# A change to a kernel

A Trainium2 kernel in raw Bass. Each change is traced through the code before it is run; then its result is given, and at the end why.

## The inputs

From the reference program:

~~~python
kernel_name = 'mk_xattn_seq_d1_seqx_r2_7c8501'
~~~

The reference program's inputs, by name, type and shape:

~~~text
x: float32 [8, 512, 1024]
ctx_2048: float32 [8, 512, 1024]
mask_Bx1x2048_bf1: bool [8, 1, 1024]
L0_xattn_Wq: float32 [512, 512]
L0_xattn_bq: float32 [512]
L0_xattn_Wk: float32 [512, 512]
L0_xattn_bk: float32 [512]
L0_xattn_Wv: float32 [512, 512]
L0_xattn_bv: float32 [512]
~~~

## The kernel

This version passes the check below. Parts that the changes do not touch are left out, as marked.

~~~python
from contextlib import ExitStack
import concourse.bass as bass
from concourse import mybir
F32 = mybir.dt.float32
F32R = mybir.dt.float32r
U8 = mybir.dt.uint8
ALU = mybir.AluOpType
ACT = mybir.ActivationFunctionType
AX_X = mybir.AxisListType.X
AX_XY = mybir.AxisListType.XY
P = 128
EPS = 1e-5
MASKED = 2.0 ** 127
def wait(eng, sem, value):
    if isinstance(value, int) and value <= 0:
        return
    eng.wait_ge(sem, value)
def settled_wait(eng, sem, value):
    wait(eng, sem, value)
    if not isinstance(value, int):
        eng.nop(nofuse=True)
class Maxima:
    HD = 32
    GH = P // HD
    QH = 512
    MASK_ROW, MAX_ROW, ROWS = 3 * HD, 3 * HD + 1, 3 * HD + 3
    JOBS = 8
    SUM_PAIR, TURN_PAIR = 0, 1
    def __init__(self, nc, ctx, T, scratch):
        GH = self.GH
        self.KT = T // P
        self.scratch = scratch
        def sb(name, shape, dt):
            return ctx.enter_context(nc.sbuf_tensor(name, shape, dt))
        def psum(name, shape):
            return ctx.enter_context(nc.psum_tensor(name, shape, F32))
        def sem(name):
            return ctx.enter_context(nc.semaphore(name))
        self.q_sb = sb("q_sb", [P, GH, T], F32R)
        self.k_sb = sb("k_sb", [P, GH, T], F32R)
        self.negmax = sb("negmax", [P, 2, self.KT], F32)
        self.negmax_rows = sb("negmax_rows", [self.KT, 2, P], F32R)
        self.ones = sb("ones", [P, self.HD], F32)
        self.ident = sb("ident", [P, P], F32)
        self.qk_max = psum("qk_max", [P, 2, 2, self.QH])
        self.pv = psum("pv", [P, self.QH])
        self.ones_done = sem("ones_done")
        self.ident_in = sem("ident_in")
        self.qk_in = [sem(f"qk_in{i}") for i in range(GH)]
        self.maxrow_in = [sem(f"maxrow_in{i}") for i in range(GH)]
        self.max_ready = sem("max_ready")
        self.max_taken = sem("max_taken")
        self.turned = sem("turned")
        self.rows_hi = sem("rows_hi")
        self.rows_done = sem("rows_done")
        self.score_ready = sem("score_ready")
        self.pv_taken = sem("pv_taken")
    def constants(self, pool):
        pool.memset(self.k_sb[self.MASK_ROW:self.ROWS, :, :].bitcast(F32), 1.0).then_inc(self.ones_done, 1)
        pool.wait_ge(self.ones_done, 1)
        pool.memset(self.q_sb[self.MASK_ROW:self.ROWS, :, :].bitcast(F32), 1.0).then_inc(self.ones_done, 1)
        pool.wait_ge(self.ones_done, 2)
        pool.memset(self.ones[:, :], 1.0).then_inc(self.ones_done, 1)
    def load_qk(self, sp, g, j):
        GH, HD = self.GH, self.HD
        q_hi, q_lo, k_hi, k_lo, v_t, mask_f, mask_b = self.scratch
        gg, s = g + j // GH, j % GH
        rows = bass.ds(gg * P + s * HD, HD)
        wait(sp, self.score_ready, 2 * self.JOBS * (4 * g + j - GH + 1))
        for part, (q_src, k_src) in enumerate(((q_hi, k_hi), (q_hi, k_lo), (q_lo, k_hi))):
            at = slice(part * HD, (part + 1) * HD)
            sp.dma_start(self.q_sb[at, s, :].bitcast(F32), q_src[rows, :]).then_inc(self.qk_in[s], 16)
            sp.dma_start(self.k_sb[at, s, :].bitcast(F32), k_src[rows, :]).then_inc(self.qk_in[s], 16)
        sp.dma_start(self.k_sb[self.MASK_ROW:self.MASK_ROW + 1, s, :].bitcast(F32),
                     mask_b[bass.ds(gg, 1), :]).then_inc(self.qk_in[s], 16)
    def load_maxrow(self, sp, g, j):
        s = j % self.GH
        sp.wait_ge(self.rows_done, 4 * g + j + 1)
        for n in range(2):
            sp.dma_start(self.q_sb[self.MAX_ROW + n:self.MAX_ROW + n + 1, s, :].bitcast(F32).rearrange(
                             "a (t q) -> a t q", q=P),
                         self.negmax_rows[:, n, :].bitcast(F32)
                         ).then_inc(self.maxrow_in[s], 16)
    def max_job(self, pe, g, j, n):
        s, head = j % self.GH, 4 * g + j
        if n == 0:
            pe.wait_ge(self.qk_in[s], 7 * 16 * (g + j // self.GH + 1))
        wait(pe, self.max_taken, self.JOBS * head + n - 1)
        for half in range(2):
            cols = slice(half * self.QH, (half + 1) * self.QH)
            mm = pe.matmul(self.qk_max[:, (n + 1) % 2, half, :], self.q_sb[0:self.MAX_ROW, s, n * P:(n + 1) * P],
                           self.k_sb[0:self.MAX_ROW, s, cols], start=True, stop=True)
        mm.then_inc(self.max_ready, 1)
    def turn(self, pe, g, j, jobs):
        pe.wait_ge(self.max_taken, jobs)
        pe.transpose(self.qk_max[0:self.KT, self.TURN_PAIR, 0, 0:P], self.negmax[:, j % 2, :],
                     self.ident[:, :]).then_inc(self.turned, 1)
    def take_max(self, dve, g, j, n):
        head = 4 * g + j
        dve.wait_ge(self.max_ready, self.JOBS * head + n + 1)
        if n == 0:
            wait(dve, self.turned, head - 1)
        dve.tensor_reduce(self.negmax[:, j % 2, n:n + 1], self.qk_max[:, (n + 1) % 2, :, :], AX_XY, ALU.max,
                          negate=True).then_inc(self.max_taken, 1)
    def take_rows(self, dve, g, j):
        head = 4 * g + j
        turned = self.qk_max[0:self.KT, self.TURN_PAIR, 0, 0:P]
        dve.wait_ge(self.turned, head + 1)
        if j:
            dve.wait_ge(self.maxrow_in[j - 1], 32 * (g + 1))
        dve.tensor_copy(self.negmax_rows[:, 0, :], turned).then_inc(self.rows_hi, 1)
        dve.wait_ge(self.rows_hi, head + 1)
        dve.tensor_tensor(self.negmax_rows[:, 1, :], turned, self.negmax_rows[:, 0, :].bitcast(F32),
                          ALU.subtract).then_inc(self.rows_done, 1)
TILES_PER_GROUP = 64
def bank_of(i):
    return 1 if i == TILES_PER_GROUP - 1 else i % 3
def before_in_bank(i):
    at = i - 1
    while bank_of(at % TILES_PER_GROUP) != bank_of(i):
        at -= 1
    return at
def project(nc, x, kv, mask, wqT, bq, wkT, bk, wvT, bv, ident_in, scratch, norm_ab, mx):
    B, C, T = x.shape
    CT = C // P
    TT = T // P
    HALF = 512
    NH = T // HALF
    HD = 32
    HEADS = C // HD
    BANKS = 3
    TILES = CT * NH
    TPB = 2 * TILES + TT
    MAX0, TURN0, ROWS0, MAX1 = 2, 11, 11, 12
    assert TPB % BANKS == 0 and CT == 4 and NH == 2
    q_hi, q_lo, k_hi, k_lo, v_t, mask_f, mask_b = scratch
    with ExitStack() as ctx:
        def sb(name, shape, dt):
            return ctx.enter_context(nc.sbuf_tensor(name, shape, dt))
        def sem(name):
            return ctx.enter_context(nc.semaphore(name))
# ... lines 142 to 167 left out
        ps = [ctx.enter_context(nc.psum_tensor(f"proj{i}", [P, HALF], F32)) for i in range(BANKS)]
# ... lines 169 to 197 left out
        def _(sp):
            def load_w(j, w):
                sp.dma_start(w_raw[j], w.rearrange("(c p) o -> p c o", p=P)).then_inc(w_in[j], 16)
            def load_x(b, r):
                wait(sp, lo_done, 8 * b - 3 + r)
                sp.dma_start(raw[:, r, :], channels(x, b, r)).then_inc(raw_in[r], 16)
            def load_kv(b, r):
                settled_wait(sp, lo_done, 8 * b + 1 + r)
                sp.wait_ge(xm_done, 4 * b + 1 + r)
                sp.dma_start(raw[:, r, :], channels(kv, b, r)).then_inc(raw_in[r], 16)
            def channels(src, b, r):
                if isinstance(b, int):
# ... lines 210 to 221 left out
            def store(b, n, o):
                sp.wait_ge(evac_done, TPB * b + TILES * n + 2 * o + 2)
                rows = bass.ds(b * C + o * P, P)
                hi, lo = ((q_hi, q_lo), (k_hi, k_lo))[n]
                sp.dma_start(hi[rows, :], out_hi[:, o % 2, :].bitcast(F32)).then_inc(stored[o % 2], 16)
                sp.dma_start(lo[rows, :], out_lo[:, o % 2, :].bitcast(F32)).then_inc(stored[o % 2], 16)
            def store_v(b, part):
                sp.wait_ge(evac_done, TPB * b + 2 * TILES + (part + 1) * TT // 2)
                tiles = slice(part * TT // 2, (part + 1) * TT // 2)
                for g in range(CT):
                    sp.dma_start(v_t[bass.ds(b * C + g * P, P), :].rearrange(
                                     "p (h t d) -> p h t d", h=4, d=HD)[:, :, tiles, :],
                                 v_sb[:, 4 * g:4 * g + 4, tiles, :]).then_inc(v_stored, 16)
            load_mask(0)
            load_w(0, wqT)
            for r in range(CT):
                load_x(0, r)
            sp.dma_start(bqk[:, 0, :], bq).then_inc(consts_in, 16)
            sp.dma_start(bqk[:, 1, :], bk).then_inc(consts_in, 16)
            sp.dma_start(bv_sb[:, :], bv.rearrange("(a o) -> a o", a=1).broadcast_to([P, C])).then_inc(consts_in, 16)
            load_w(1, wkT)
            load_w(2, wvT)
            sp.dma_start(mx.ident[:, :], ident_in).then_inc(mx.ident_in, 16)
            def body(b, first=False, last=False):
                if last:
                    for s in stored:
                        sp.wait_ge(s, 4 * 32)
                    sp.wait_ge(mask_stored, B * CT * 32)
                    mx.load_qk(sp, 0, 0)
                for o in range(CT):
                    if first and o < 2:
                        load_kv(b, 2 * o)
                        load_kv(b, 2 * o + 1)
                    if first and o == 2:
                        store_masks(0)
                    if not last and o == 2:
                        load_mask(b + 1)
                    if not last and o == 3:
                        for r in range(CT):
                            load_x(b + 1, r)
                    store(b, 0, o)
                    if last and o < 2:
                        mx.load_qk(sp, 0, o + 1)
                for o in range(CT):
                    if not last and o == 3:
                        store_masks(b + 1)
                    store(b, 1, o)
                if last:
                    mx.load_maxrow(sp, 0, 0)
                else:
                    for r in range(CT):
                        load_kv(b + 1, r)
                for part in range(2):
                    store_v(b, part)
# ... lines 276 to 281 left out
        def _(pool):
            mx.constants(pool)
        @block.scalar
        def _(act):
            def weight_hi(j):
                act.wait_ge(w_in[j], 16)
                act.activation(w_hi[:, j, :, :], w_raw[j], ACT.Copy).then_inc(w_hi_done, 1)
            def part_hi(b, first, r):
                wait(act, mm_done, TPB * b - TPB + TILES if first == 0 else TPB * b)
                act.wait_ge(raw_in[r], 32 * b + (16 if first == 0 else 32))
                act.activation(in_hi[:, first + r, :], raw[:, r, :], ACT.Copy).then_inc(hi_done, 1)
            def square(b, r):
                act.wait_ge(xm_done, 4 * b + r + 1)
                if r == 0:
                    wait(act, stat_done, 2 * b)
                act.activation(xm[:, :], xm[:, :], ACT.Square, accum_out=sq4[:, r:r + 1]).then_inc(sq_done, 1)
            def evacuate_hi(b, n, i):
                o, half = i // NH, i % NH
                t = TILES * n + i
                act.wait_ge(mm_done, TPB * b + t + 1)
                if half == 0:
                    wait(act, stored[o % 2], 32 * (4 * b + 2 * n + o // 2))
                act.activation(out_hi[:, o % 2, half * HALF:(half + 1) * HALF], ps[t % BANKS][:, :],
                               ACT.Identity, bias=bqk[:, n, o:o + 1]).then_inc(outhi_done, 1)
            weight_hi(0)
            for r in range(CT):
                part_hi(0, 0, r)
            act.wait_ge(consts_in, 48)
            def body(b, first=False, last=False):
                for i in range(TILES):
                    evacuate_hi(b, 0, i)
                    if first and 1 <= i <= CT:
                        square(0, i - 1)
                    if first and i == CT - 1:
                        weight_hi(1)
                    if first and i in (CT, CT + 1):
                        part_hi(0, 4, 2 * (i - CT))
                        part_hi(0, 4, 2 * (i - CT) + 1)
                    if not first and i < CT:
                        part_hi(b, 4, i)
                for i in range(TILES):
                    evacuate_hi(b, 1, i)
                    if first and i == CT:
                        weight_hi(2)
                    if not last and i < CT:
                        part_hi(b + 1, 0, i)
                if last:
                    act.wait_ge(chain, 5)
                    act.activation(mean2[:, :], var[:, :], ACT.Sqrt).then_inc(root, 1)
                else:
                    for r in range(CT):
                        square(b + 1, r)
            over_batches(act, body)
        @block.vector
        def _(dve):
            def weight_lo(j):
                dve.wait_ge(w_hi_done, j + 1)
                dve.tensor_tensor(w_lo[:, j, :, :], w_raw[j], w_hi[:, j, :, :].bitcast(F32),
                                  ALU.subtract).then_inc(w_lo_done, 1)
            def take_mask(b):
                settled_wait(dve, mask_in, 16 * b + 16)
# ... lines 343 to 346 left out
                dve.tensor_scalar(mask_row, mask_sb[mx.MASK_ROW:mx.MASK_ROW + 1, :], MASKED, -MASKED, ALU.mult,
                                  ALU.add).then_inc(maskrow_done, 1)
                dve.tensor_reduce(nval[:, bass.ds(b, 1)], mask_sb[:, :], AX_X, ALU.add).then_inc(nval_done, 1)
            def part_lo(b, first, r):
                dve.wait_ge(hi_done, 8 * b + first + r + 1)
                wait(dve, mm_done, TPB * b - TPB + TILES if first == 0 else TPB * b)
                dve.tensor_tensor(in_lo[:, first + r, :], raw[:, r, :], in_hi[:, first + r, :].bitcast(F32),
                                  ALU.subtract).then_inc(lo_done, 1)
            def times_mask(b, r):
                settled_wait(dve, sq_done, 4 * b + r)
# ... lines 357 to 359 left out
                dve.tensor_tensor_reduce(xm[:, :], raw[:, r, :], mask_sb[:, :], 1.0, 0.0, ALU.mult,
                                         ALU.add, sum4[:, r:r + 1]).then_inc(xm_done, 1)
            def keep_sums(b):
                dve.wait_ge(xm_done, 4 * b + 4)
# ... lines 364 to 366 left out
            def evacuate_lo(b, n, i):
                o, half = i // NH, i % NH
                t = TILES * n + i
                dve.wait_ge(outhi_done, 2 * TILES * b + t + 1)
                if half == 0:
                    wait(dve, stored[o % 2], 32 * (4 * b + 2 * n + o // 2))
                cols = slice(half * HALF, (half + 1) * HALF)
                dve.scalar_tensor_tensor(out_lo[:, o % 2, cols], ps[t % BANKS][:, :], bqk[:, n, o:o + 1],
                                         out_hi[:, o % 2, cols].bitcast(F32), ALU.add,
                                         ALU.subtract).then_inc(evac_done, 1)
            def evacuate_v(b, i):
                t = 2 * TILES + i
                settled_wait(dve, mm_done, TPB * b + t + 1)
                wait(dve, v_stored, 32 * CT * b)
                dve.tensor_tensor(v_sb[:, :, i, :], ps[t % BANKS][:, :].rearrange("p (h d) -> p h d", d=HD),
                                  bv_sb[:, :].rearrange("p (h d) -> p h d", d=HD),
                                  ALU.add).then_inc(evac_done, 1)
            def norm():
                dve.wait_ge(stat_done, 2 * B)
# ... lines 386 to 389 left out
                def grouped(t):
                    return t[:, :].rearrange("p (b c) -> p b c", c=CT)
# ... lines 392 to 395 left out
                dve.wait_ge(chain, 4)
                dve.tensor_tensor(sqs[:, :], var[:, :], mean2[:, :], ALU.subtract).then_inc(root, 1)
                dve.wait_ge(root, 1)
                dve.tensor_scalar(var[:, :], sqs[:, :], 0.0, EPS, ALU.max, ALU.add).then_inc(chain, 1)
                dve.wait_ge(root, 2)
                dve.reciprocal(norm_ab[:, 0, :], mean2[:, :]).then_inc(chain, 1)
                dve.wait_ge(chain, 6)
                dve.scalar_tensor_tensor(norm_ab[:, 1, :], mean[:, :], -1.0, norm_ab[:, 0, :], ALU.mult,
                                         ALU.mult).then_inc(chain, 1)
                dve.wait_ge(chain, 7)
            def first_heads(t):
                if MAX0 <= t < MAX0 + mx.KT:
                    mx.take_max(dve, 0, 0, t - MAX0)
                if t == ROWS0:
                    mx.take_rows(dve, 0, 0)
                if MAX1 <= t < MAX1 + mx.KT:
                    mx.take_max(dve, 0, 1, t - MAX1)
            dve.wait_ge(mx.ones_done, 1)
            take_mask(0)
            weight_lo(0)
            for r in range(CT):
                part_lo(0, 0, r)
            dve.wait_ge(consts_in, 48)
            def body(b, first=False, last=False):
                for i in range(TILES):
                    evacuate_lo(b, 0, i)
                    if first and i < CT:
                        times_mask(0, i)
                    if first and i == CT - 1:
                        weight_lo(1)
                    if first and i in (CT, CT + 1):
                        part_lo(0, 4, 2 * (i - CT))
                        part_lo(0, 4, 2 * (i - CT) + 1)
                    if not first and i < CT:
                        part_lo(b, 4, i)
                    if last:
                        first_heads(i)
                if first:
                    keep_sums(0)
                for i in range(TILES):
                    evacuate_lo(b, 1, i)
                    if first and i == CT + 2:
                        weight_lo(2)
                    if not last and i < CT:
                        part_lo(b + 1, 0, i)
                    if not last and i == CT:
                        take_mask(b + 1)
                    if last:
                        first_heads(TILES + i)
                for i in range(TT):
                    evacuate_v(b, i)
                    if not last and i < CT:
                        times_mask(b + 1, i)
                    if not last and i == CT:
                        keep_sums(b + 1)
                    if last:
                        first_heads(2 * TILES + i)
                    if last and i == CT:
                        norm()
            over_batches(dve, body)
        @block.tensor
        def _(pe):
            def products(b, t, pairs):
                wait(pe, evac_done, TPB * b + t - BANKS + 1)
                for n, (lhsT, rhs) in enumerate(pairs):
                    mm = pe.matmul(ps[t % BANKS][:, :], lhsT, rhs, start=(n == 0), stop=(n == len(pairs) - 1))
                mm.then_inc(mm_done, 1)
            def parts(a_hi, a_lo, b_hi, b_lo):
                return [(a_hi, b_hi), (a_hi, b_lo), (a_lo, b_hi)]
            def first_heads(t):
                if t == MAX0:
                    pe.wait_ge(mx.ones_done, 3)
                if MAX0 <= t < MAX0 + mx.KT:
                    mx.max_job(pe, 0, 0, t - MAX0)
                if t == TURN0:
                    pe.wait_ge(mx.ident_in, 16)
                    mx.turn(pe, 0, 0, mx.JOBS)
                if MAX1 <= t < MAX1 + mx.KT:
                    if t == MAX1:
                        pe.wait_ge(mx.rows_done, 1)
                    mx.max_job(pe, 0, 1, t - MAX1)
            def body(b, first=False, last=False):
                for n in range(2):
                    if first:
                        pe.wait_ge(w_lo_done, n + 1)
                    pe.wait_ge(lo_done, 8 * b + 4 + 4 * n)
                    for i in range(TILES):
                        out = slice((i // NH) * P, (i // NH + 1) * P)
                        cols = slice((i % NH) * HALF, (i % NH + 1) * HALF)
                        pairs = []
                        for c in range(CT):
                            pairs += parts(w_hi[:, n, c, out], w_lo[:, n, c, out],
                                           in_hi[:, 4 * n + c, cols], in_lo[:, 4 * n + c, cols])
                        products(b, TILES * n + i, pairs)
                        if last:
                            first_heads(TILES * n + i)
                if first:
                    pe.wait_ge(w_lo_done, 3)
                for i in range(TT):
                    rows = slice(i * P, (i + 1) * P)
                    pairs = []
                    for c in range(CT):
                        pairs += parts(in_hi[:, 4 + c, rows], in_lo[:, 4 + c, rows],
                                       w_hi[:, 2, c, :], w_lo[:, 2, c, :])
                    products(b, 2 * TILES + i, pairs)
                    if last:
                        first_heads(2 * TILES + i)
            over_batches(pe, body)
def attend(nc, x, out, scratch, sum_rows, recip_rows, norm_ab, mx):
    B, C, T = x.shape
    HD, GH, QH, JOBS, ROWS = mx.HD, mx.GH, mx.QH, mx.JOBS, mx.ROWS
    NG = B * C // P
    KT = T // P
    TILES = ((0, 1, 2), (3, 4, 5), (6, 7))
    PHASES = len(TILES)
    SCALE = float(HD) ** -0.5
# ... lines 512 to 515 left out
    with ExitStack() as ctx:
        def sb(name, shape, dt):
            return ctx.enter_context(nc.sbuf_tensor(name, shape, dt))
        def psum(name, shape):
            return ctx.enter_context(nc.psum_tensor(name, shape, F32))
        def sem(name):
            return ctx.enter_context(nc.semaphore(name))
# ... lines 523 to 535 left out
        recip = sb("recip", [P, T], F32)
        sum_sb = sb("sum_sb", [P, T], F32)
        sum_c = sb("sum_c", [P, GH, T // P], F32)
        recip_mask = sb("recip_mask", [P, 2, GH, T // P], F32)
        recip_m = sb("recip_m", [P, GH, T // P], F32)
        ab = sb("ab", [P, 2], F32)
        score = psum("score", [P, 3, QH])
        q_sb, k_sb, qk_max, pv, ones = mx.q_sb, mx.k_sb, mx.qk_max, mx.pv, mx.ones
        max_taken, score_ready, pv_taken, maxrow_in = mx.max_taken, mx.score_ready, mx.pv_taken, mx.maxrow_in
        v_in = [sem(f"v_in{i}") for i in range(GH)]
        probs_ready = sem("probs_ready")
        vsq_ready = sem("vsq_ready")
        pv_done = sem("pv_done")
# ... lines 549 to 561 left out
        recip_in = sem("recip_in")
        scaled = sem("scaled")
        meansq_done = sem("meansq_done")
        var_done = sem("var_done")
        relu_done = sem("relu_done")
        std_done = sem("std_done")
        x_in = sem("x_in")
        ab_done = sem("ab_done")
        xn_done = sem("xn_done")
        prod_done = sem("prod_done")
        out_done = sem("out_done")
        out_stored = sem("out_stored")
        block = ctx.enter_context(nc.Block())
        LAST = NG - 1
        LATE = 2
        HEADS = GH * NG
        def over_groups(eng, body):
            for g in range(3):
                body(g)
            with eng.Fori(3, LAST) as g:
                body(g)
            body(LAST)
        def is_last(g):
            return isinstance(g, int) and g == LAST
        def exists(f):
            return not isinstance(f, int) or f >= 0
        def has_head(g, j):
            return not (is_last(g) and j >= GH)
        def halves():
            return [slice(h * QH, (h + 1) * QH) for h in range(2)]
        @block.sync
        def _(sp):
# ... lines 594 to 606 left out
            def sums_to_queries(f):
                sp.wait_ge(sums_taken, 2 * f + 2)
                sp.dma_start(sum_rows[bass.ds(f * GH, GH), :], sum_sb[0:P:HD, :]).then_inc(sums_stored, 16)
                sp.wait_ge(sums_stored, 16 * (f + 1))
                wait(sp, recipm_done, f)
# ... lines 612 to 625 left out
            def load_x(f):
                wait(sp, out_stored, 16 * f)
                sp.dma_start(x_sb, x_rows[bass.ds(f * P, P), :]).then_inc(x_in, 16)
            def store_out(f):
                sp.wait_ge(out_done, 2 * f + 2)
                sp.dma_start(out_rows[bass.ds(f * P, P), :], x_sb).then_inc(out_stored, 16)
            for j in range(3):
                load_v(0, j)
            def body(g):
                for j in range(GH):
                    if has_head(g, j + 1):
                        mx.load_maxrow(sp, g, j + 1)
                    if has_head(g, j + 3):
                        mx.load_qk(sp, g, j + 3)
                        load_v(g, j + 3)
                    if j == 0 and exists(g - 1):
                        regroup(g - 1)
                    if j == 1 and exists(g - 1):
                        sums_to_queries(g - 1)
                    if j == 2 and exists(g - 1):
                        recip_to_channels(g - 1)
                    if j == 3 and exists(g - 2):
                        store_out(g - 2)
                    if j == 3 and exists(g - 1):
                        load_x(g - 1)
# ... lines 651 to 656 left out
            store_out(LAST)
            sp.wait_ge(out_stored, 16 * NG)
        @block.tensor
        def _(pe):
            def scores(g, j, kt, half):
                if kt == 0 and half == 0:
                    pe.wait_ge(maxrow_in[j], 32 * (g + 1))
                i = 2 * KT * j + 2 * kt + half
                wait(pe, probs_ready, TILES_PER_GROUP * g + before_in_bank(i) + 1)
                pe.matmul(score[:, bank_of(i), :], k_sb[0:ROWS, j, kt * P:(kt + 1) * P],
                          q_sb[0:ROWS, j, halves()[half]], start=True, stop=True).then_inc(score_ready, 1)
            def products(g, j, p):
                head = 4 * g + j
                pe.wait_ge(probs_ready, 2 * KT * head + 2 * TILES[p][-1] + 2)
                if p == 0:
                    pe.wait_ge(vsq_ready, 2 * (head + 1))
                    wait(pe, pv_taken, head)
                for kt in TILES[p]:
                    for half, cols in enumerate(halves()):
                        mm = pe.matmul(pv[64 * half:64 * half + 64, :], vv_sb[:, j, kt, :],
                                       probs[:, j % 2, kt, cols], start=(kt == 0), stop=(kt == KT - 1))
                mm.then_inc(pv_done, 1)
            def sums(f, jobs):
                late = (GH - LATE) if is_last(f) else 0
                pe.wait_ge(totalled, 4 * f + 4 - late)
                wait(pe, late_total, late)
                pe.wait_ge(max_taken, jobs)
                for half, cols in enumerate(halves()):
                    for h in range(GH):
                        mm = pe.matmul(qk_max[h * HD:(h + 1) * HD, mx.SUM_PAIR, half, :], ones[:, :],
                                       added[:, h, cols], start=True, stop=True)
                    mm.then_inc(sums_ready, 1)
            def body(g):
                for j in range(GH):
                    head = 4 * g + j
                    for p in range(PHASES):
                        if p == 1 and has_head(g, j + 1):
                            mx.turn(pe, g, j + 1,
                                    JOBS * (head + 2) + len(TILES[0]) if has_head(g, j + 2) else JOBS * HEADS)
                        for kt in TILES[p]:
                            if kt == 4:
                                scores(g, j, kt, 0)
                            if has_head(g, j + 2):
                                if kt == 1 and j == 1 and exists(g - 1):
                                    pe.wait_ge(sums_taken, 2 * g)
                                if kt == 4:
                                    pe.wait_ge(mx.rows_done, head + 2)
                                mx.max_job(pe, g, j + 2, kt)
                            if kt != 4:
                                scores(g, j, kt, 0)
                            scores(g, j, kt, 1)
                        if p:
                            products(g, j, p - 1)
                        elif j:
                            products(g, j - 1, PHASES - 1)
                        elif exists(g - 1):
                            products(g - 1, GH - 1, PHASES - 1)
                        if j == 0 and p == PHASES - 1 and exists(g - 1):
                            sums(g - 1, JOBS * (head + 3))
            over_groups(pe, body)
            products(LAST, GH - 1, PHASES - 1)
            sums(LAST, JOBS * HEADS)
        @block.scalar
        def _(act):
            def square_v(g, j):
                s = j % GH
                act.wait_ge(v_in[s], 16 * (g + j // GH + 1))
                wait(act, pv_done, PHASES * (4 * g + j - GH + 1))
                v = v_sb[:, s, :].rearrange("p (k d) -> p k d", d=HD)
                act.activation(vv_sb[:, s, :, 0:HD], v, ACT.Copy).then_inc(vsq_ready, 1)
                act.activation(vv_sb[:, s, :, HD:2 * HD], v, ACT.Square).then_inc(vsq_ready, 1)
            def exp(g, j, kt):
                head = 4 * g + j
                if kt == 0:
                    wait(act, pv_done, PHASES * (head - 1))
                    late = head - 1 - (4 * LAST + LATE) if is_last(g) else 0
                    wait(act, totalled, head - 1 - max(late, 0))
                    wait(act, late_total, late)
                for half, cols in enumerate(halves()):
# ... lines 736 to 739 left out
            def take_pv(g, j):
                act.wait_ge(pv_done, PHASES * (4 * g + j + 1))
                wait(act, regrouped[j], 64 * g)
                act.activation(pv_sb[:, j, :], pv[:, :], ACT.Copy).then_inc(pv_taken, 1)
# ... lines 744 to 749 left out
            def mean_squared(f):
                act.wait_ge(scaled, 2 * f + (1 if is_last(f) else 2))
                wait(act, prod_done, 2 * f)
                act.activation(std, mean, ACT.Square).then_inc(meansq_done, 1)
# ... lines 754 to 758 left out
            def relu(f):
                act.wait_ge(var_done, f + 1)
                act.activation(sq[:, :], sq[:, :], ACT.Relu).then_inc(relu_done, 1)
            def root(f):
                act.wait_ge(relu_done, f + 1)
                act.activation(std, sq[:, :], ACT.Sqrt).then_inc(std_done, 1)
            square_v(0, 0)
            square_v(0, 1)
            def body(g):
                for j in range(GH):
                    for p in range(PHASES):
                        for kt in TILES[p]:
                            exp(g, j, kt)
                        if p == 0 and j == 0 and exists(g - 2):
                            mean_squared(g - 2)
                        if p == 0 and j:
                            take_pv(g, j - 1)
                        if p == 0 and not j and exists(g - 1):
                            take_pv(g - 1, GH - 1)
                        if p == 1 and j and has_head(g, j + 1):
                            square_v(g, j + 1)
                        if p == 2 and j == 3 and has_head(g, j + 2):
                            square_v(g, j + 2)
                        if p == 1 and j == 0 and exists(g - 2):
                            normalise(g - 2)
                            relu(g - 2)
                        if p == 2 and j == 0 and exists(g - 2):
                            root(g - 2)
                        if p == 2 and j == 0 and exists(g - 1):
                            take_sums(g - 1)
# ... lines 789 to 800 left out
        def _(dve):
            def add_first(g, j, half):
                head = 4 * g + j
                cols = halves()[half]
                dve.wait_ge(probs_ready, 2 * KT * head + 6)
                late = head - 1 - (4 * LAST + LATE) if is_last(g) else 0
                if half == 0:
                    wait(dve, totalled, head - 1 - max(late, 0))
                dve.tensor_reduce(first3[:, j % 2, cols], probs[:, j % 2, 0:3, cols].rearrange("p k q -> p q k"),
                                  AX_X, ALU.add).then_inc(first_added, 1)
            def add_late(j):
                head, done = 4 * LAST + j, 5 * (j - LATE)
                if j == LATE:
                    dve.wait_ge(totalled, head)
                dve.wait_ge(probs_ready, 2 * KT * head + 10)
                dve.tensor_tensor(last5[:, :], probs[:, j % 2, 3, :], probs[:, j % 2, 4, :], ALU.add
                                  ).then_inc(late_added, 1)
                for n, kt in enumerate((5, 6, 7)):
                    dve.wait_ge(probs_ready, 2 * KT * head + 2 * kt + 2)
                    dve.wait_ge(late_added, done + n + 1)
                    dve.tensor_tensor(last5[:, :], last5[:, :], probs[:, j % 2, kt, :], ALU.add
# ... lines 822 to 828 left out
            def invert(f):
# ... lines 830 to 834 left out
                dve.tensor_reduce(recip_m[:, :, :], recip_mask[:, :, :, :].rearrange("p n h e -> p h e n"),
                                  AX_X, ALU.mult).then_inc(recipm_done, 1)
            def take_ab(f):
                wait(dve, xn_done, f)
                for n in range(2):
                    dve.tensor_copy(ab[:, n:n + 1], norm_ab[:, n, bass.ds(f, 1)]).then_inc(ab_done, 1)
            def times_std(f, half):
                cols = halves()[half]
# ... lines 843 to 845 left out
            def plus_mean(f, half):
                cols = halves()[half]
                dve.wait_ge(prod_done, 2 * f + half + 1)
                dve.tensor_tensor(x_sb[:, cols], x_sb[:, cols], mean[:, cols], ALU.add).then_inc(out_done, 1)
            def body(g):
                for j in range(GH):
                    for p in range(PHASES):
                        if p == 1 and has_head(g, j + 1):
                            mx.take_rows(dve, g, j + 1)
                        if has_head(g, j + 2):
                            for n in TILES[p]:
                                mx.take_max(dve, g, j + 2, n)
                        if p:
                            add_first(g, j, p - 1)
                        if is_last(g) and j > LATE and p == 0:
                            add_late(j - 1)
                        if j == 2 and p == 0 and exists(g - 1):
                            invert(g - 1)
                            take_ab(g - 1)
# ... lines 865 to 878 left out
            dve.wait_ge(scaled, 2 * LAST + 2)
            dve.tensor_tensor(sq[:, :], sq[:, :], std, ALU.subtract).then_inc(var_done, 1)
            for half in range(2):
                times_std(LAST, half)
                plus_mean(LAST, half)
        @block.gpsimd
        def _(pool):
            def add_last(g, j, n):
                head, kt = 4 * g + j, n + 4
                pool.wait_ge(probs_ready, 2 * KT * head + 2 * kt + 2)
                if n == 0:
                    wait(pool, totalled, head)
                    pool.tensor_tensor(last5[:, :], probs[:, j % 2, 3, :], probs[:, j % 2, 4, :], ALU.add
                                       ).then_inc(last_added, 1)
                else:
                    pool.wait_ge(last_added, 4 * head + n)
                    pool.tensor_tensor(last5[:, :], last5[:, :], probs[:, j % 2, kt, :], ALU.add
                                       ).then_inc(last_added, 1)
            def total(g, j):
                head = 4 * g + j
                pool.wait_ge(last_added, 4 * head + 4)
                pool.wait_ge(first_added, 2 * head + 2)
                if j == 0:
                    wait(pool, sums_ready, 2 * g)
                pool.tensor_tensor(added[:, j, :], last5[:, :], first3[:, j % 2, :], ALU.add).then_inc(totalled, 1)
            def divide(f):
                pool.wait_ge(recip_in, 64 * (f + 1))
                for s in regrouped:
                    pool.wait_ge(s, 64 * (f + 1))
                wait(pool, out_done, 2 * f)
                pool.tensor_tensor(mean, mean_raw[:, :], recip[:, :], ALU.mult).then_inc(scaled, 1)
                pool.tensor_tensor(sq[:, :], sq_raw[:, :], recip[:, :], ALU.mult).then_inc(scaled, 1)
            def variance(f):
                pool.wait_ge(meansq_done, f + 1)
                pool.tensor_tensor(sq[:, :], sq[:, :], std, ALU.subtract).then_inc(var_done, 1)
            def times_std(f):
                pool.wait_ge(std_done, f + 1)
                pool.wait_ge(xn_done, f + 1)
                pool.tensor_tensor(x_sb, x_sb, std, ALU.mult).then_inc(prod_done, 2)
            def plus_mean(f):
                pool.wait_ge(prod_done, 2 * f + 2)
                pool.tensor_tensor(x_sb, x_sb, mean, ALU.add).then_inc(out_done, 2)
            def body(g):
                for j in range(GH):
                    late = is_last(g) and j >= LATE
                    if j == 0 and exists(g - 1):
                        for n in range(2, 4):
                            add_last(g - 1, GH - 1, n)
                        total(g - 1, GH - 1)
                    if j and not (late and j > LATE):
                        for n in range(2, 4):
                            add_last(g, j - 1, n)
                        total(g, j - 1)
                    if j == 0 and exists(g - 2):
                        variance(g - 2)
                    if j == 1 and exists(g - 2):
                        times_std(g - 2)
                    if j == 2 and exists(g - 2):
                        plus_mean(g - 2)
                    if j == 3 and exists(g - 1):
                        divide(g - 1)
                    if not late:
                        for n in range(2):
                            add_last(g, j, n)
            over_groups(pool, body)
            variance(LAST - 1)
def cross_attention(nc, x, kv, mask, wqT, bq, wkT, bk, wvT, bv, ident_in, out):
    B, C, T = x.shape
    groups = B * C // P
    def dram(name, shape):
        return nc.dram_tensor(name, shape, F32, kind="Internal").ap()
    scratch = [dram(n, (B * C, T)) for n in ("q_hi", "q_lo", "k_hi", "k_lo", "v_rows")]
    scratch += [dram(n, (groups, T)) for n in ("mask_rows", "mask_bias_rows")]
    sum_rows = dram("sum_rows", (groups * 4, T))
    recip_rows = dram("recip_rows", (groups * 4, T))
    with ExitStack() as ctx:
        norm_ab = ctx.enter_context(nc.sbuf_tensor("norm_ab", [P, 2, groups], F32))
        mx = Maxima(nc, ctx, T, scratch)
        project(nc, x, kv, mask, wqT, bq, wkT, bk, wvT, bv, ident_in, scratch, norm_ab, mx)
        attend(nc, x, out, scratch, sum_rows, recip_rows, norm_ab, mx)
def kernel(x, ctx_2048, mask_Bx1x2048_bf1, L0_xattn_Wq, L0_xattn_bq, L0_xattn_Wk, L0_xattn_bk, L0_xattn_Wv,
           L0_xattn_bv):
    import numpy as np
    import concourse.bacc as bacc
    from concourse.bass_utils import run_bass_kernel_spmd
    arrays = {
        "x": np.ascontiguousarray(x),
        "kv": np.ascontiguousarray(ctx_2048),
        "mask": np.ascontiguousarray(mask_Bx1x2048_bf1),
        "wq_t": np.ascontiguousarray(np.asarray(L0_xattn_Wq).T),
        "bq": np.ascontiguousarray(np.asarray(L0_xattn_bq).reshape(-1, P).T),
        "wk_t": np.ascontiguousarray(np.asarray(L0_xattn_Wk).T),
        "bk": np.ascontiguousarray(np.asarray(L0_xattn_bk).reshape(-1, P).T),
        "wv_t": np.ascontiguousarray(np.asarray(L0_xattn_Wv).T),
        "bv": np.ascontiguousarray(L0_xattn_bv),
        "identity": np.eye(P, dtype=np.float32),
    }
    nc = bacc.Bacc("TRN2", target_bir_lowering=False, num_devices=1)
    args = [nc.dram_tensor(n, a.shape, mybir.dt.from_np(a.dtype), kind="ExternalInput").ap()
            for n, a in arrays.items()]
    out = nc.dram_tensor("out", arrays["x"].shape, F32, kind="ExternalOutput").ap()
    cross_attention(nc, *args, out)
    return run_bass_kernel_spmd(nc, [arrays], core_ids=[0]).results[0]["out"]
~~~

## The check

Each version is built for the chip and then run in the instruction-level simulator with its race detector on. The run must end, and the outputs must be finite and agree with the reference within bounds. A version can fail by a data race, a semaphore race, a deadlock, NaN or inf, wrong values, a read of memory that it has not written, or a refusal by the build. The simulator fills memory that was never written with NaN and refuses most reads of bytes that still belong to an earlier tile. The race detector takes semaphore waits and drains, with what follows from them, as order. Queue order serves between TensorE's matmuls and transposes, except in the row-tile case below; on another engine it does not order a compute instruction's write after an earlier compute instruction's read, whatever the distance. It also counts as data races, when nothing orders them, two engines on one PSUM bank and 32-partition quadrant, reads included; two matmuls from different row tiles of one tiling mode into one bank and quadrant; and two Pool instructions in which different Q7 cores both read or both write the same 16 partitions, the cores being counted from each operand's start partition. A wait on an engine's compute instruction covers its earlier compute instructions. Most reads of SBUF or PSUM bytes last written under another tensor's name are refused, padding included.

## Change 1, to the kernel above

~~~diff
--- before.py
+++ after.py
@@ -25,7 +25,8 @@
     QH = 512
     MASK_ROW, MAX_ROW, ROWS = 3 * HD, 3 * HD + 1, 3 * HD + 3
     JOBS = 8
-    SUM_PAIR, TURN_PAIR = 0, 1
+    SUM_PAIR = 0
+    HI, LO, MAX = 0, 8, 16
     def __init__(self, nc, ctx, T, scratch):
         GH = self.GH
         self.KT = T // P
@@ -38,20 +39,17 @@
             return ctx.enter_context(nc.semaphore(name))
         self.q_sb = sb("q_sb", [P, GH, T], F32R)
         self.k_sb = sb("k_sb", [P, GH, T], F32R)
-        self.negmax = sb("negmax", [P, 2, self.KT], F32)
-        self.negmax_rows = sb("negmax_rows", [self.KT, 2, P], F32R)
+        self.maxima = sb("maxima", [P, self.HD], F32)
+        self.turned = sb("turned", [P, self.HD], F32)
         self.ones = sb("ones", [P, self.HD], F32)
-        self.ident = sb("ident", [P, P], F32)
         self.qk_max = psum("qk_max", [P, 2, 2, self.QH])
         self.pv = psum("pv", [P, self.QH])
         self.ones_done = sem("ones_done")
-        self.ident_in = sem("ident_in")
         self.qk_in = [sem(f"qk_in{i}") for i in range(GH)]
         self.maxrow_in = [sem(f"maxrow_in{i}") for i in range(GH)]
         self.max_ready = sem("max_ready")
         self.max_taken = sem("max_taken")
-        self.turned = sem("turned")
-        self.rows_hi = sem("rows_hi")
+        self.parts_done = sem("parts_done")
         self.rows_done = sem("rows_done")
         self.score_ready = sem("score_ready")
         self.pv_taken = sem("pv_taken")
@@ -61,6 +59,7 @@
         pool.memset(self.q_sb[self.MASK_ROW:self.ROWS, :, :].bitcast(F32), 1.0).then_inc(self.ones_done, 1)
         pool.wait_ge(self.ones_done, 2)
         pool.memset(self.ones[:, :], 1.0).then_inc(self.ones_done, 1)
+        pool.memset(self.maxima[:, :], 0.0).then_inc(self.ones_done, 1)
     def load_qk(self, sp, g, j):
         GH, HD = self.GH, self.HD
         q_hi, q_lo, k_hi, k_lo, v_t, mask_f, mask_b = self.scratch
@@ -76,10 +75,10 @@
     def load_maxrow(self, sp, g, j):
         s = j % self.GH
         sp.wait_ge(self.rows_done, 4 * g + j + 1)
-        for n in range(2):
-            sp.dma_start(self.q_sb[self.MAX_ROW + n:self.MAX_ROW + n + 1, s, :].bitcast(F32).rearrange(
-                             "a (t q) -> a t q", q=P),
-                         self.negmax_rows[:, n, :].bitcast(F32)
+        for b in range(P // self.HD):
+            to = self.q_sb[self.MAX_ROW:self.ROWS, s, :].bitcast(F32).rearrange("a (n b c) -> a n b c", b=P // self.HD,
+                                                                               c=self.HD)
+            sp.dma_start(to[:, :, b, :], self.turned[b * self.HD:b * self.HD + 2 * self.KT, :]
                          ).then_inc(self.maxrow_in[s], 16)
     def max_job(self, pe, g, j, n):
         s, head = j % self.GH, 4 * g + j
@@ -91,27 +90,28 @@
             mm = pe.matmul(self.qk_max[:, (n + 1) % 2, half, :], self.q_sb[0:self.MAX_ROW, s, n * P:(n + 1) * P],
                            self.k_sb[0:self.MAX_ROW, s, cols], start=True, stop=True)
         mm.then_inc(self.max_ready, 1)
-    def turn(self, pe, g, j, jobs):
-        pe.wait_ge(self.max_taken, jobs)
-        pe.transpose(self.qk_max[0:self.KT, self.TURN_PAIR, 0, 0:P], self.negmax[:, j % 2, :],
-                     self.ident[:, :]).then_inc(self.turned, 1)
     def take_max(self, dve, g, j, n):
         head = 4 * g + j
         dve.wait_ge(self.max_ready, self.JOBS * head + n + 1)
         if n == 0:
-            wait(dve, self.turned, head - 1)
-        dve.tensor_reduce(self.negmax[:, j % 2, n:n + 1], self.qk_max[:, (n + 1) % 2, :, :], AX_XY, ALU.max,
-                          negate=True).then_inc(self.max_taken, 1)
+            wait(dve, self.rows_done, head)
+        dve.tensor_reduce(self.maxima[:, self.MAX + n:self.MAX + n + 1], self.qk_max[:, (n + 1) % 2, :, :], AX_XY,
+                          ALU.max).then_inc(self.max_taken, 1)
     def take_rows(self, dve, g, j):
-        head = 4 * g + j
-        turned = self.qk_max[0:self.KT, self.TURN_PAIR, 0, 0:P]
-        dve.wait_ge(self.turned, head + 1)
-        if j:
-            dve.wait_ge(self.maxrow_in[j - 1], 32 * (g + 1))
-        dve.tensor_copy(self.negmax_rows[:, 0, :], turned).then_inc(self.rows_hi, 1)
-        dve.wait_ge(self.rows_hi, head + 1)
-        dve.tensor_tensor(self.negmax_rows[:, 1, :], turned, self.negmax_rows[:, 0, :].bitcast(F32),
-                          ALU.subtract).then_inc(self.rows_done, 1)
+        head, KT = 4 * g + j, self.KT
+        dve.wait_ge(self.max_taken, self.JOBS * (head + 1))
+        dve.tensor_reduce(self.maxima[:, self.HI:self.HI + KT].bitcast(F32R),
+                          self.maxima[:, self.MAX:self.MAX + KT].rearrange("p (n o) -> p n o", o=1),
+                          AX_X, ALU.add, negate=True).then_inc(self.parts_done, 1)
+        dve.wait_ge(self.parts_done, 2 * head + 1)
+        dve.tensor_reduce(self.maxima[:, self.LO:self.LO + KT].bitcast(F32R),
+                          self.maxima[:, :].rearrange("p (t n) -> p n t", n=KT)[:, :, 0:3:2],
+                          AX_X, ALU.add, negate=True).then_inc(self.parts_done, 1)
+        dve.wait_ge(self.parts_done, 2 * head + 2)
+        if not (isinstance(head, int) and head == 0):
+            last = j - 1
+            dve.wait_ge(self.maxrow_in[last % self.GH], 64 * (g + last // self.GH + 1))
+        dve.transpose(self.turned[:, :], self.maxima[:, :]).then_inc(self.rows_done, 1)
 TILES_PER_GROUP = 64
 def bank_of(i):
     return 1 if i == TILES_PER_GROUP - 1 else i % 3
@@ -120,7 +120,7 @@
     while bank_of(at % TILES_PER_GROUP) != bank_of(i):
         at -= 1
     return at
-def project(nc, x, kv, mask, wqT, bq, wkT, bk, wvT, bv, ident_in, scratch, norm_ab, mx):
+def project(nc, x, kv, mask, wqT, bq, wkT, bk, wvT, bv, scratch, norm_ab, mx):
     B, C, T = x.shape
     CT = C // P
     TT = T // P
@@ -131,7 +131,7 @@
     BANKS = 3
     TILES = CT * NH
     TPB = 2 * TILES + TT
-    MAX0, TURN0, ROWS0, MAX1 = 2, 11, 11, 12
+    MAX0, ROWS0, MAX1, ROWS1 = 2, 11, 12, 21
     assert TPB % BANKS == 0 and CT == 4 and NH == 2
     q_hi, q_lo, k_hi, k_lo, v_t, mask_f, mask_b = scratch
     with ExitStack() as ctx:
@@ -241,7 +241,6 @@
             sp.dma_start(bv_sb[:, :], bv.rearrange("(a o) -> a o", a=1).broadcast_to([P, C])).then_inc(consts_in, 16)
             load_w(1, wkT)
             load_w(2, wvT)
-            sp.dma_start(mx.ident[:, :], ident_in).then_inc(mx.ident_in, 16)
             def body(b, first=False, last=False):
                 if last:
                     for s in stored:
@@ -408,6 +407,8 @@
                     mx.take_max(dve, 0, 0, t - MAX0)
                 if t == ROWS0:
                     mx.take_rows(dve, 0, 0)
+                if t == ROWS1:
+                    mx.take_rows(dve, 0, 1)
                 if MAX1 <= t < MAX1 + mx.KT:
                     mx.take_max(dve, 0, 1, t - MAX1)
             dve.wait_ge(mx.ones_done, 1)
@@ -467,12 +468,7 @@
                     pe.wait_ge(mx.ones_done, 3)
                 if MAX0 <= t < MAX0 + mx.KT:
                     mx.max_job(pe, 0, 0, t - MAX0)
-                if t == TURN0:
-                    pe.wait_ge(mx.ident_in, 16)
-                    mx.turn(pe, 0, 0, mx.JOBS)
                 if MAX1 <= t < MAX1 + mx.KT:
-                    if t == MAX1:
-                        pe.wait_ge(mx.rows_done, 1)
                     mx.max_job(pe, 0, 1, t - MAX1)
             def body(b, first=False, last=False):
                 for n in range(2):
@@ -539,6 +535,7 @@
         recip_mask = sb("recip_mask", [P, 2, GH, T // P], F32)
         recip_m = sb("recip_m", [P, GH, T // P], F32)
         ab = sb("ab", [P, 2], F32)
+        table = sb("table", [P, 1], F32)
         score = psum("score", [P, 3, QH])
         q_sb, k_sb, qk_max, pv, ones = mx.q_sb, mx.k_sb, mx.qk_max, mx.pv, mx.ones
         max_taken, score_ready, pv_taken, maxrow_in = mx.max_taken, mx.score_ready, mx.pv_taken, mx.maxrow_in
@@ -565,6 +562,7 @@
         var_done = sem("var_done")
         relu_done = sem("relu_done")
         std_done = sem("std_done")
+        table_back = sem("table_back")
         x_in = sem("x_in")
         ab_done = sem("ab_done")
         xn_done = sem("xn_done")
@@ -660,7 +658,7 @@
         def _(pe):
             def scores(g, j, kt, half):
                 if kt == 0 and half == 0:
-                    pe.wait_ge(maxrow_in[j], 32 * (g + 1))
+                    pe.wait_ge(maxrow_in[j], 64 * (g + 1))
                 i = 2 * KT * j + 2 * kt + half
                 wait(pe, probs_ready, TILES_PER_GROUP * g + before_in_bank(i) + 1)
                 pe.matmul(score[:, bank_of(i), :], k_sb[0:ROWS, j, kt * P:(kt + 1) * P],
@@ -690,21 +688,13 @@
                 for j in range(GH):
                     head = 4 * g + j
                     for p in range(PHASES):
-                        if p == 1 and has_head(g, j + 1):
-                            mx.turn(pe, g, j + 1,
-                                    JOBS * (head + 2) + len(TILES[0]) if has_head(g, j + 2) else JOBS * HEADS)
                         for kt in TILES[p]:
-                            if kt == 4:
-                                scores(g, j, kt, 0)
                             if has_head(g, j + 2):
                                 if kt == 1 and j == 1 and exists(g - 1):
                                     pe.wait_ge(sums_taken, 2 * g)
-                                if kt == 4:
-                                    pe.wait_ge(mx.rows_done, head + 2)
                                 mx.max_job(pe, g, j + 2, kt)
-                            if kt != 4:
-                                scores(g, j, kt, 0)
-                            scores(g, j, kt, 1)
+                            for half in range(2):
+                                scores(g, j, kt, half)
                         if p:
                             products(g, j, p - 1)
                         elif j:
@@ -762,6 +752,7 @@
             def root(f):
                 act.wait_ge(relu_done, f + 1)
                 act.activation(std, sq[:, :], ACT.Sqrt).then_inc(std_done, 1)
+                act.activation(table[:, :], ones[:, 0:1], ACT.Exp).then_inc(table_back, 1)
             square_v(0, 0)
             square_v(0, 1)
             def body(g):
@@ -850,11 +841,11 @@
             def body(g):
                 for j in range(GH):
                     for p in range(PHASES):
-                        if p == 1 and has_head(g, j + 1):
-                            mx.take_rows(dve, g, j + 1)
                         if has_head(g, j + 2):
                             for n in TILES[p]:
                                 mx.take_max(dve, g, j + 2, n)
+                            if p == PHASES - 1:
+                                mx.take_rows(dve, g, j + 2)
                         if p:
                             add_first(g, j, p - 1)
                         if is_last(g) and j > LATE and p == 0:
@@ -942,7 +933,7 @@
                             add_last(g, j, n)
             over_groups(pool, body)
             variance(LAST - 1)
-def cross_attention(nc, x, kv, mask, wqT, bq, wkT, bk, wvT, bv, ident_in, out):
+def cross_attention(nc, x, kv, mask, wqT, bq, wkT, bk, wvT, bv, out):
     B, C, T = x.shape
     groups = B * C // P
     def dram(name, shape):
@@ -954,7 +945,7 @@
     with ExitStack() as ctx:
         norm_ab = ctx.enter_context(nc.sbuf_tensor("norm_ab", [P, 2, groups], F32))
         mx = Maxima(nc, ctx, T, scratch)
-        project(nc, x, kv, mask, wqT, bq, wkT, bk, wvT, bv, ident_in, scratch, norm_ab, mx)
+        project(nc, x, kv, mask, wqT, bq, wkT, bk, wvT, bv, scratch, norm_ab, mx)
         attend(nc, x, out, scratch, sum_rows, recip_rows, norm_ab, mx)
 def kernel(x, ctx_2048, mask_Bx1x2048_bf1, L0_xattn_Wq, L0_xattn_bq, L0_xattn_Wk, L0_xattn_bk, L0_xattn_Wv,
            L0_xattn_bv):
@@ -971,7 +962,6 @@
         "bk": np.ascontiguousarray(np.asarray(L0_xattn_bk).reshape(-1, P).T),
         "wv_t": np.ascontiguousarray(np.asarray(L0_xattn_Wv).T),
         "bv": np.ascontiguousarray(L0_xattn_bv),
-        "identity": np.eye(P, dtype=np.float32),
     }
     nc = bacc.Bacc("TRN2", target_bir_lowering=False, num_devices=1)
     args = [nc.dram_tensor(n, a.shape, mybir.dt.from_np(a.dtype), kind="ExternalInput").ap()
~~~

### Trace

1. The diff, hunk by hunk.
 - Class constants: `TURN_PAIR` goes; `HI, LO, MAX = 0, 8, 16` arrive as column offsets.
 - Buffers: `negmax`, `negmax_rows` and `ident` go; `maxima` and `turned`, both [128, 32] F32, arrive. Semaphores `ident_in`, `turned` and `rows_hi` go; `parts_done` arrives.
 - `constants`: a fourth Pool memset, of all of `maxima`, with a fourth increment of `ones_done`.
 - `load_maxrow`: four DMAs from `turned` in place of two.
 - `turn` is removed; `take_max` writes positive maxima; `take_rows` makes high and low parts and a VectorE transpose.
 - `project`: identity input removed, `ROWS1 = 21` added, PE turn and its `rows_done` wait removed.
 - `attend`: `table` and `table_back` added; `maxrow_in` threshold 64; PE loop simplified; one `Exp` added in `root`; `take_rows` moved to the last phase for head j+2.
 - `kernel`: the identity array goes.

2. Values in `take_rows`. The first reduce sums one element and negates, so HI = -round(m) in columns 0–7. The second views 32 columns as (t n) with n=8 and takes t = 0 and 2, that is HI and MAX. Its result is -(HI + m) = round(m) - m. HI + LO = -m up to the rounding of LO, as the old rows gave. The reduces write F32R views of an F32 tensor. Whether the builder counts an F32R add output as low precision is not settled by the printed lines; the Trainium skill does not say. This remains a residual risk of refusal.

3. Layout. The Trainium skill's VectorE page says the VectorE transpose works on separate 32×32 blocks. Thus turned[32b+c, r] = maxima[32b+r, c]. Block b has HI on partitions 32b..32b+7 and LO on 32b+8..32b+15. The DMA takes 16×32 elements, and `to[:, :, b, :]` is [2, 8, 32]: row a, job n, query n*128 + 32b + r. The source order a*8+n agrees. For b=3 the source is partitions 96..111, within 128. The destination steps partitions only in dim 0. Four DMAs at 16 give 64 per head, which matches `64 * (g + 1)` in `scores`.

4. Reuse of `turned`: may the next transpose overwrite rows a DMA still reads? For head 1, last = 0 and the wait is `maxrow_in[0]` ≥ 64. For head (0, 4), last = 3, slot 3, and the threshold is 64*(0+0+1) = 64. For head (g, 5), last = 4 is slot 0 with 64*(g+2), wanted from group g+1's first head. Each is the full total of the previous head, so the reuse is closed.

5. Reuse of `maxima` between heads: head h begins with `wait(dve, self.rows_done, head)`, so transposes 0..h-1 have finished reading. HI waits for `max_taken` ≥ 8(h+1), LO for `parts_done` ≥ 2h+1, the transpose for 2h+2. The VectorE-to-VectorE chain is ordered by semaphores.

6. Does progress survive? In `project`, DVE takes job n of head 0 at t = 2..9, rows at 11, head 1 at 12..19, rows at 21. At 21 it needs `maxrow_in[0]` = 64. SP issues `load_maxrow(0, 0)` after `store(1, 3)`, which needs evacuations through t=15; that is earlier in DVE's list. PE's head 1 job 0 needs `max_taken` 7. No cycle there.
 In `attend`, body (0,0): DVE's `take_rows` for head 2 waits for head 1's DMAs. SP issues `load_maxrow(0, 1)` first in that body, and `rows_done` is already 2. For body j=3, `take_rows` of head 5 wants head 4's DMAs, issued at the start of that SP body. Parts of SP's body are left out (`regroup`, `sums_to_queries`, `recip_to_channels`, `load_v`), so nothing is claimed of their waits.

7. PSUM: `turn` used pair 1, and its removal removes the waits on `turned`. Pair reuse still has `max_taken` ≥ 8*head + n - 1 in `max_job`. The sums use pair 0 with `max_taken` ≥ 8*(head+3), and the next pair-0 job (n=1, j=1) still waits for `sums_taken`. In q_sb, row 97 is outside `0:self.MAX_ROW`, so max jobs do not read the rows the new DMAs write. SP's earlier `load_qk` wait on `score_ready` covers the previous scores of the slot.

8. New ACT operand: `ones[:, 0:1]` is written by Pool's third memset, and its use in another block comes long after. `table` has no reader, and `table_back` has no waiter. [128,1] SBUF to SBUF with `Exp` is a legal ScalarE form.

9. Who writes `maxima` columns 24..31 before the transpose reads all 32? The fourth memset:
 `pool.memset(self.maxima[:, :], 0.0).then_inc(self.ones_done, 1)`.
 It also writes columns 0..23. Which wait orders it before DVE's first `take_max`? DVE's own wait is `dve.wait_ge(mx.ones_done, 1)`. PE has `pe.wait_ge(mx.ones_done, 3)` at t == MAX0, and its max job then increments `max_ready`, which DVE waits for. Values in Pool order: k_sb gives 1, q_sb gives 2, ones gives 3, maxima gives 4. So DVE inherits the first three memsets only. A wait covers earlier instructions of the engine, not the one after.

10. Could a left-out line wait for 4? The old code made three increments in `constants`, and the unchanged lines passed with it; the diff adds no such wait. DVE's removed waits (`turned`, `rows_hi`) gave nothing here either. Pool's stream in `project` is only `mx.constants(pool)`, so no other Pool instruction publishes the fourth memset before the block ends. The DVE accesses occur within the same block. `rows_done` for head 0 is a wait on 0, which `wait` skips.
 Therefore the memset and DVE's tensor_reduce into column 16 are two unordered writes to the same bytes, and HI, LO and the transpose read follow unordered too. In time the memset is likely finished long before, so NaN or wrong values are unlikely; the race detector counts order, not elapsed time.

11. Is it instead a semaphore race? The value 3 is reached by Pool's in-order third increment, and the fourth only raises it for a ≥ wait. Two full-height memsets from partition 0 use the same Q7 cores per partition, so that Pool rule is not touched.

12. Weighing: the missing wait for the fourth increment is certain on every schedule and is met at head 0's first maximum in the last batch. The F32R reduce check is a lesser doubt that would come earlier, at build. The forecast is a data race on `maxima` between Pool's memset and VectorE.

Verdict before the run: it fails with a data race (chance of passing: 8 in 100).

### Result

The version was refused by the build.

~~~text
ValueError: Not accumulating in float32! This might be a precision bug. Fix or silence `with nc.allow_low_precision(reason=...):`
  line 196, in over_batches: body(B - 1, last=True)
  line 445, in body: first_heads(TILES + i)
  line 409, in first_heads: mx.take_rows(dve, 0, 0)
  line 103, in take_rows: dve.tensor_reduce(self.maxima[:, self.HI:self.HI + KT].bitcast(F32R),
~~~

## Trying a fix

The build stops in `take_rows` (line 103), reached from `first_heads(TILES + i)`: "Not accumulating in float32". The change forms HI with a `tensor_reduce` whose op is `ALU.add` and whose output is an F32R bitcast, the refusal that step 2 left open. The LO reduce makes the same slip. A repair can keep the F32R rounding without an accumulation. HI sums one element, so a multiply by -1.0 serves; LO is HI * -1.0 - m, one `scalar_tensor_tensor`, the form `evacuate_lo` uses. Dropping the bitcast would lose the rounding. Behind the refusal stands the race of steps 9 and 10: PE waits for `ones_done` 3, while the `maxima` memset gives 4. That wait precedes every max job, so raising it reaches VectorE through `max_ready`.

~~~diff
--- before.py
+++ after.py
@@ -101,11 +101,12 @@
         head, KT = 4 * g + j, self.KT
         dve.wait_ge(self.max_taken, self.JOBS * (head + 1))
-        dve.tensor_reduce(self.maxima[:, self.HI:self.HI + KT].bitcast(F32R),
-                          self.maxima[:, self.MAX:self.MAX + KT].rearrange("p (n o) -> p n o", o=1),
-                          AX_X, ALU.add, negate=True).then_inc(self.parts_done, 1)
+        dve.tensor_scalar(self.maxima[:, self.HI:self.HI + KT].bitcast(F32R),
+                          self.maxima[:, self.MAX:self.MAX + KT], -1.0, 1.0, ALU.mult,
+                          ALU.mult).then_inc(self.parts_done, 1)
         dve.wait_ge(self.parts_done, 2 * head + 1)
-        dve.tensor_reduce(self.maxima[:, self.LO:self.LO + KT].bitcast(F32R),
-                          self.maxima[:, :].rearrange("p (t n) -> p n t", n=KT)[:, :, 0:3:2],
-                          AX_X, ALU.add, negate=True).then_inc(self.parts_done, 1)
+        dve.scalar_tensor_tensor(self.maxima[:, self.LO:self.LO + KT].bitcast(F32R),
+                                 self.maxima[:, self.HI:self.HI + KT], -1.0,
+                                 self.maxima[:, self.MAX:self.MAX + KT], ALU.mult,
+                                 ALU.subtract).then_inc(self.parts_done, 1)
         dve.wait_ge(self.parts_done, 2 * head + 2)
         if not (isinstance(head, int) and head == 0):
@@ -466,5 +467,5 @@
             def first_heads(t):
                 if t == MAX0:
-                    pe.wait_ge(mx.ones_done, 3)
+                    pe.wait_ge(mx.ones_done, 4)
                 if MAX0 <= t < MAX0 + mx.KT:
                     mx.max_job(pe, 0, 0, t - MAX0)
~~~

Neither new instruction reduces, and the values stay -round(m) and round(m) - m. The counts of `parts_done` do not change. Four increments of `ones_done` exist, so the PE wait ends and the memset precedes every access to `maxima`. What remains is whether `tensor_scalar` accepts an F32R output, and faults the early refusal hid: the transpose, the reuse of `turned`, and left-out SP waits that could close a cycle. These weigh less than the cured faults. Chance of passing: 80 in 100.

The patched version passed the check.

The run confirms that the build takes both new forms and that the whole check passes; the patched version was not run on a chip. The patch cures the refusal: no accumulation into F32R is left in `take_rows`. The LO edit and the rise from 3 to 4 were not tested alone, so neither is proven needed. The first maximum job now also waits for one more memset; VectorE's own `dve.wait_ge(mx.ones_done, 1)` could carry the 4 instead. No part of the change is given up.

## Why change 1 failed

The rule comes from the message: the builder refuses a VectorE `tensor_reduce` that accumulates into a type other than float32, unless the code silences the check with `nc.allow_low_precision(reason=...)`. Here the operation is `ALU.add` and the output is F32R, and one summand per output did not exempt the instruction. Before the change these lines were protected by their form: the parts were made with `tensor_copy` and a `tensor_tensor` subtract, and the max reduce wrote F32 `negmax`.

On a chip. The build refuses this version, so no program exists and nothing reaches a chip.

The trace in hindsight. Step 2 reached the right line and left it open: "Whether the builder counts an F32R add output as low precision is not settled by the printed lines". The check names a refusal by the build only in general, and no printed line of the passing version shows an add reduction into F32R: the types of `nval`, `first3`, `sum4` and `sq4`, which its printed add reductions write, are declared in left-out lines. So the printed lines gave this form no cover.

Step 12 then ranked the doubt as "a lesser doubt that would come earlier, at build", below a race that only a built program can show. The ranking was the error.

The race of steps 9 and 10 follows from the code, but no run shows it: the failing version was never built, and the patched version raises the PE wait together with the other edits. The other counts checked, such as 64 per head and the 7 for head 1's first job, are kept in the patched version, which passed.

To carry over. When a change writes a `tensor_reduce` with `ALU.add` into an F32R view, even over one element, expect the builder's float32 accumulation check to refuse it unless `nc.allow_low_precision` is in force; an elementwise multiply or subtract can write the rounded parts instead. Settle such a build doubt before ranking races that need a built program.
